# A change to a kernel

A Trainium2 kernel in Tile for eight cores. Each change is traced through the code before it is run; then its result is given, and at the end why.

## The inputs

From the reference program:

~~~python
kernel_name = 'mk_xattn_ffn_d1_seqx_r4_beda4d'
~~~

The reference program's inputs, by name, type and shape, before any split over the cores:

~~~text
x: bfloat16 [4, 512, 512]
ctx_1024: bfloat16 [4, 512, 256]
fside_BxSx2_0: bfloat16 [4, 512, 2]
L0_xattn_Wq: bfloat16 [512, 512]
L0_xattn_Wkv: bfloat16 [256, 1024]
L0_xattn_Wout: bfloat16 [512, 512]
L0_xattn_bout: bfloat16 [512]
L0_ffn_w1: bfloat16 [2048, 512]
L0_ffn_w2: bfloat16 [512, 2048]
L0_ffn_gamma: bfloat16 [512]
~~~

## The kernel

This version passes the check below.

~~~python
from contextlib import ExitStack
import ml_dtypes
import numpy as np
import concourse.bass as bass
import concourse.tile as tile
from concourse import mybir
from concourse.libnrt import PhysicalAddress, get_dma_mask_from_physical
F32 = mybir.dt.float32
F16 = mybir.dt.float16
BF = mybir.dt.bfloat16
ALU = mybir.AluOpType
ACT = mybir.ActivationFunctionType
AX = mybir.AxisListType
ENG = mybir.EngineType
MAGIC = 12582912.0
LIMIT = 240.0 * 240.0
GROUPS = [list(range(8))]
def input_shard_spec():
    b = ("core_a", "core_b")
    e = ("core_a", "core_b", "hbm")
    return {
        "x": (b, "hbm", None),
        "ctx_1024": (b, None, None),
        "fside_BxSx2_0": (b, None, None),
        "L0_ffn_w1": (e, None),
        "L0_ffn_w2": (None, e),
    }
def _consts():
    row = np.arange(128)
    bf = ml_dtypes.bfloat16
    f32c = np.zeros((128, 32), np.float32)
    f32c[:, 0:8] = np.tile(10000.0 ** (-np.arange(4) / 4.0) / (2 * np.pi), 2)[None, :]
    f32c[:, 8:12] = (row // 16 % 4)[:, None] == np.arange(4)[None, :]
    f32c[:, 12:20] = (row // 16)[:, None] == np.arange(8)[None, :]
    f32c[:, 20] = 1e-11
    sel = np.zeros((16, 2, 128), np.float32)
    d = row % 16
    sel[8 + d // 2, 0, row] = 1.0
    sel[d // 2, 1, row] = np.where(d % 2 == 0, -1.0, 1.0)
    return np.eye(128).astype(bf), f32c, sel.reshape(16, 256).astype(bf)
def kernel(tc, ins, outs):
    nc = tc.nc
    x, ctx, pos = ins["x"], ins["ctx_1024"], ins["fside_BxSx2_0"]
    Wq, Wkv, Wout = ins["L0_xattn_Wq"], ins["L0_xattn_Wkv"], ins["L0_xattn_Wout"]
    bout, w1, w2, gamma = ins["L0_xattn_bout"], ins["L0_ffn_w1"], ins["L0_ffn_w2"], ins["L0_ffn_gamma"]
    out = outs[0]
    identc, f32c, selc = _consts()
    seld = nc.inline_tensor(selc, name="selc")
    identd = nc.inline_tensor(identc, name="identc")
    f32d = nc.inline_tensor(f32c, name="f32c")
    V, P, S, T = nc.vector, nc.gpsimd, nc.scalar, nc.tensor
    with (
        tc.tile_pool(name="sb", bufs=1) as sb,
        tc.tile_pool(name="wk", bufs=2) as wk,
        tc.psum_pool(name="psq", bufs=2) as psq,
        tc.psum_pool(name="psu", bufs=1) as psu,
        tc.psum_pool(name="psm", bufs=1) as psm,
        ExitStack() as order_,
    ):
        every = {ENG.Activation, ENG.Pool, ENG.SP, ENG.DVE, ENG.PE}
        order_.enter_context(tc.manual_schedule(engines=every))
        def sbt(shape, dt, name):
            return sb.tile(shape, dt, name=name)
        once = {}
        def sb1(shape, dt, name):
            if name not in once:
                once[name] = sbt(shape, dt, name)
            return once[name]
        M = psm.tile([128, 512], F32, name="M")
        MK = [psm.tile([128, 512], F32, name=f"MK{i}") for i in range(2)]
        Ub = psu.tile([128, 512], F32, name="Ub")
        def mh(i, dt, n):
            return M[:, 256 * i : 256 * i + 256].bitcast(dt)[:, 0:n]
        ident = sbt([128, 128], BF, "ident")
        ident16 = sbt([128, 128], F16, "ident16")
        cst = sbt([128, 32], F32, "cst")
        sel = sbt([16, 256], BF, "sel")
        pos6 = sbt([128, 6, 2], BF, "pos6")
        xt = sbt([128, 2, 512], BF, "xt")
        ct = sbt([128, 4, 256], BF, "ct")
        wq = [sbt([128, 4, 256], BF, f"wq{i}") for i in range(2)]
        wk_ = [sbt([128, 2, 256], BF, f"wk_{i}") for i in range(2)]
        wv = sbt([128, 2, 512], BF, "wv")
        wo = sbt([128, 4, 512], BF, "wo")
        w1s = sbt([128, 2, 512], BF, "w1s")
        w2s = sbt([128, 4, 256], BF, "w2s")
        gam = sbt([128, 512], BF, "gam")
        bob = sbt([128, 512], BF, "bob")
        xb = sbt([128, 2, 512], BF, "xb")
        wkvv = Wkv.rearrange("(c p) f -> p c f", p=128)
        wqv = Wq.rearrange("(c p) f -> p c f", p=128)
        pid = S.partition_id()
        S.dma_start(out=pos6[:, 4:6, :], in_=pos[0, bass.ds((pid % 2) * 256, 256), :].rearrange("(p t) c -> p t c", t=2))
        D = nc.sync.dma_start
        D(out=xt[:], in_=x[0].rearrange("(p t) f -> p t f", t=2))
        D(out=cst[:], in_=f32d[:, :])
        D(out=pos6[:, 0:4, :], in_=pos[0].rearrange("(p t) c -> p t c", t=4))
        D(out=ct[:], in_=ctx[0].rearrange("(p t) f -> p t f", t=4))
        D(out=ident[:], in_=identd[:, :])
        D(out=sel[:], in_=seld[:, :])
        D(out=wk_[0][:], in_=wkvv[:, :, 0:256])
        D(out=wq[0][:], in_=wqv[:, :, 0:256])
        D(out=wv[:], in_=wkvv[:, :, 512:1024])
        D(out=wk_[1][:], in_=wkvv[:, :, 256:512])
        D(out=wq[1][:], in_=wqv[:, :, 256:512])
        D(out=w1s[:], in_=w1.rearrange("(c p) f -> p c f", p=128))
        D(out=w2s[:], in_=w2.rearrange("(c p) f -> p c f", p=128))
        D(out=wo[:], in_=Wout.rearrange("(c p) f -> p c f", p=128))
        D(out=bob[:], in_=bout[:].partition_broadcast(128))
        D(out=gam[:], in_=gamma[:].partition_broadcast(128))
        one = sbt([128, 1], F32, "one")
        junk = sbt([128, 512], BF, "junk")
        vaug = sbt([128, 4, 32, 18], BF, "vaug")
        onesf = sbt([128, 128], F32, "onesf")
        maskb = sbt([128, 8, 128], BF, "maskb")
        warm = sbt([128, 512], BF, "warm")
        V.memset(warm[:], 0.0)
        V.memset(one[:], 0.0)
        V.memset(vaug[:, :, :, 16], 1.0)
        V.memset(onesf[:], 1.0)
        S.activation(junk[:, 0:1], one[:], ACT.Sin)
        for _ in range(8):
            T.matmul(Ub[:], lhsT=warm[:, 0:128], rhs=warm[:], start=True, stop=True)
        st = sbt([128, 2, 6], F32, "st")
        mv = sbt([128, 2, 2], F32, "mv")
        I32 = mybir.dt.int32
        def rsqrt_steps(y, hv, var, eps):
            tmp = sb1([128, 2], F32, "rsqrt")[:, 0 : y.free_size()]
            yield V.tensor_scalar(hv, var, eps, 0.5, ALU.add, ALU.mult)
            yield V.tensor_scalar(y.bitcast(I32), hv.bitcast(I32), -0.5, float(0x5F3759DF - 2**22), ALU.mult, ALU.add)
            for _ in range(2):
                yield V.tensor_tensor(tmp, y, y, ALU.mult)
                yield V.tensor_tensor(tmp, tmp, hv, ALU.mult)
                yield V.scalar_tensor_tensor(y, tmp, 1.5, y, ALU.subtract, ALU.mult)
        def rsqrt(*a):
            for _ in rsqrt_steps(*a):
                pass
        hv = sbt([128, 2], F32, "hv")
        ys = sbt([128, 2], F32, "ys")
        xc = sbt([128, 2, 512], BF, "xc")
        for t in range(2):
            V.bn_stats(st[:, t, :], xt[:, t, :])
        for t in range(2):
            V.bn_aggr(mv[:, t, :], st[:, t, :])
        turns = sbt([128, 6, 2, 8], F32, "turns")
        rnd = sbt([128, 96], F32, "rnd")
        tab = sbt([128, 6, 16], BF, "tab")
        V.tensor_tensor(turns[:, :, 0, :].rearrange("p t (c j) -> p t c j", c=2), pos6[:].unsqueeze(3).to_broadcast([128, 6, 2, 4]),
                        cst[:, 0:8].rearrange("p (c j) -> p c j", c=2).unsqueeze(1).to_broadcast([128, 6, 2, 4]), ALU.mult)
        V.tensor_scalar(turns[:, :, 1, :], turns[:, :, 0, :], 0.25, None, ALU.add)
        tf = turns[:].rearrange("p t s d -> p (t s d)")
        V.tensor_scalar(rnd[:], tf, MAGIC, MAGIC, ALU.add, ALU.subtract)
        V.tensor_tensor(rnd[:], tf, rnd[:], ALU.subtract)
        rstd = rsqrt_steps(ys[:], hv[:], mv[:, :, 1], 1e-5)
        wks = [sbt([128, 2, 128], BF, "wks0")]
        wqs = [sbt([128, 4, 128], BF, "wqs0")]
        def swap(dst, src, g0, g1):
            a, b = 128 * (g0 % 2), 128 * (g0 % 2) + 128 * (g1 - g0)
            for i in range(2):
                P.tensor_copy(dst[g0 // 2][:, :, a + i : b : 2], src[g0 // 2][:, :, a + 1 - i : b : 2])
        kTa = sbt([128, 4, 512], BF, "kTa")
        qTa = sbt([128, 4, 256], BF, "qTa")
        qma = sbt([128, 32, 256], BF, "qma")
        kT = [kTa[:, g, :] for g in range(4)]
        qT = [qTa[:, g, :] for g in range(4)]
        qm = [qma[:, 8 * g : 8 * g + 8, :] for g in range(4)]
        def mul(nm, g, p, tb, s, n):
            hold[nm, g, s] = wk.tile([128, n], BF, name=f"m{nm}{s}")
            V.tensor_tensor(hold[nm, g, s][:], p, tb[:, s, :], ALU.mult)
        def kp(g, s):
            w = (wk_, wks)[s][g // 2]
            for c in range(2):
                T.matmul(MK[s][:], lhsT=w[:, c, 128 * (g % 2) : 128 * (g % 2) + 128], rhs=cT[:, c, :], start=c == 0, stop=c == 1)
        def km(g, s):
            mul("k", g, MK[s][:], tabk, s, 512)
        def ka(g):
            V.tensor_tensor(kT[g], hold["k", g, 0][:], hold["k", g, 1][:], ALU.add)
        def qp(g, s):
            w = (wq, wqs)[s][g // 2]
            for c in range(4):
                T.matmul(M[:, 256 * s : 256 * s + 256], lhsT=w[:, c, 128 * (g % 2) : 128 * (g % 2) + 128], rhs=xT[:, c, :], start=c == 0, stop=c == 3)
        def qm_(g, s):
            mul("q", g, M[:, 256 * s : 256 * s + 256], tabq, s, 256)
        def qa(g):
            V.tensor_tensor(qT[g], hold["q", g, 0][:], hold["q", g, 1][:], ALU.add)
        def mask(g, t, h0=0, h1=8, E=V):
            E.tensor_tensor(qm[g][:, h0:h1, 128 * t : 128 * t + 128],
                            qT[g][:, 128 * t : 128 * t + 128].unsqueeze(1).to_broadcast([128, h1 - h0, 128]), maskb[:, h0:h1, :], ALU.mult)
        hold, vps = {}, {}
        pairs = [i ^ 1 for i in range(32)]
        def kpc(g, c):
            T.matmul(MK[g % 2][:], lhsT=wk_[g // 2][:, c, 128 * (g % 2) : 128 * (g % 2) + 128], rhs=cT[:, c, :], start=c == 0, stop=c == 1)
        def qpc(g, c0, c1):
            for c in range(c0, c1):
                T.matmul(M[:, 0:256], lhsT=wq[g // 2][:, c, 128 * (g % 2) : 128 * (g % 2) + 128], rhs=xT[:, c, :], start=c == 0, stop=c == 3)
        def kmul(g, s):
            mul("k", g, MK[g % 2][:], tabk, s, 512)
        def qmul(g, s):
            mul("q", g, M[:, 0:256], tabq, s, 256)
        def shuf(nm, g, n):
            hold[nm, g, 2] = wk.tile([128, n], BF, name=f"m{nm}2")
            V.stream_shuffle(hold[nm, g, 2][:], hold[nm, g, 1][:], pairs)
        def sub(nm, g, dst):
            V.tensor_tensor(dst[g], hold[nm, g, 0][:], hold[nm, g, 2][:], ALU.subtract)
        def vp(t, a):
            for c in range(2):
                T.matmul(a, lhsT=cT[:, c, 128 * t : 128 * t + 128], rhs=wv[:, c, :], start=c == 0, stop=c == 1)
            vps[t] = a
        def vev(t, E):
            E(vaug[:, t, :, 0:16], vps[t].rearrange("p (h d) -> p h d", d=16))
        Lt, Pt, U = {}, {}, {}
        order = [(0, 0), (1, 0), (0, 1), (1, 1), (0, 2), (0, 3), (1, 2), (1, 3)]
        steps = [(t, g, kt) for t, g in order for kt in range(4)]
        def qk(s):
            t, g, kt = steps[s]
            L = psq.tile([128, 2, 512], F32, name="L")
            for i in range(2):
                T.matmul(L[:, i, :], lhsT=kT[g][:, 128 * kt : 128 * kt + 128],
                         rhs=qm[g][:, 4 * i : 4 * i + 4, 128 * t : 128 * t + 128], start=True, stop=True)
            Lt[s] = L
        def ex(s):
            p = wk.tile([128, 8, 128], BF, name="Pt", bufs=3)
            S.activation(p[:].rearrange("p h q -> p (h q)"), Lt[s][:].rearrange("p a b -> p (a b)"), ACT.Exp, scale=0.25)
            Pt[s] = p
        def av(s):
            t, g, kt = steps[s]
            if kt == 0:
                i = s // 4 % 2
                U[t, g] = Ub[:, 136 * i : 136 * i + 136].rearrange("p (h d) -> p h d", d=17)
            for h in range(8):
                T.matmul(U[t, g][:, h, :], lhsT=Pt[s][:, h, :], rhs=vaug[:, kt, 8 * g + h, 0:17],
                         start=(kt == 0 and h == 0), stop=kt == 3, skip_group_check=True)
        an = sbt([128, 2, 512], BF, "an")
        aT = sbt([128, 4, 256], BF, "aT")
        def norm(t, g):
            u = U[t, g]
            rc = wk.tile([128, 8], F32, name="rc")
            V.reciprocal(rc[:], u[:, :, 16])
            V.tensor_tensor(an[:, t, 128 * g : 128 * g + 128].rearrange("p (h d) -> p h d", d=16), u[:, :, 0:16],
                            rc[:].unsqueeze(2).to_broadcast([128, 8, 16]), ALU.mult)
        def atr(t, g0, g1):
            if (t, g0) == (1, 3):
                pt = Ub[:, 272:336].bitcast(BF).rearrange("p (g q) -> p g q", g=1)
            else:
                pt = mh(1, BF, 128 * (g1 - g0)).rearrange("p (g q) -> p g q", q=128)
            for g in range(g0, g1):
                T.transpose(pt[:, g - g0, :], an[:, t, 128 * g : 128 * g + 128], ident[:])
            hold["a"] = pt
        def aev(t, g0, g1):
            V.tensor_copy(aT[:, g0:g1, 128 * t : 128 * t + 128], hold["a"])
        blk = sbt([128, 8], BF, "blk")
        sqk = sbt([128, 4, 512], BF, "sqk")
        sqq = sbt([128, 4, 256], BF, "sqq")
        flag = sbt([1, 1], mybir.dt.int32, "flag")
        def sq(g):
            P.tensor_tensor(sqk[:, g, :], kT[g], kT[g], ALU.mult)
            P.tensor_tensor(sqq[:, g, :], qT[g], qT[g], ALU.mult)
        mx = sbt([128, 2], BF, "mx")
        mx2 = sbt([1, 2], F32, "mx2")
        def bound(i):
            if i == 0:
                for g in range(4):
                    for t in range(6):
                        src = sqk[:, g, 128 * t : 128 * t + 128] if t < 4 else sqq[:, g, 128 * (t - 4) : 128 * (t - 3)]
                        o = 32 * t + 8 * g
                        T.matmul(M[:, o : o + 8], lhsT=src, rhs=blk[:], start=True, stop=True)
            elif i == 1:
                V.tensor_reduce(mx[:, 0:1], M[:, 0:128], AX.X, ALU.max)
                V.tensor_reduce(mx[:, 1:2], M[:, 128:192], AX.X, ALU.max)
            elif i == 2:
                pt = mh(0, BF, 256)
                for j in range(2):
                    T.transpose(pt[0:1, 128 * j : 128 * j + 128], mx[:, j : j + 1], ident[:])
            else:
                V.tensor_reduce(mx2[:], mh(0, BF, 256)[0:1, :].rearrange("p (j q) -> p j q", j=2), AX.X, ALU.max)
                V.tensor_scalar(flag[:], mx2[:, 0:1], mx2[:, 1:2], LIMIT, ALU.mult, ALU.is_le)
        def with_max():
            fq = wk.tile([128, 256], BF, name="fq")
            fk = wk.tile([128, 512], BF, name="fk")
            fv = wk.tile([128, 4, 16], BF, name="fv")
            with tc.For_i(0, 32, 1) as h:
                V.tensor_copy(fq[:], qma[:, bass.ds(h, 1), :].rearrange("p o q -> p (o q)"))
                V.tensor_copy(fk[:], kTa[:, bass.ds(h // 8, 1), :].rearrange("p o k -> p (o k)"))
                V.tensor_copy(fv[:], vaug[:, :, bass.ds(h, 1), 0:16].rearrange("p k o d -> p k (o d)"))
                for t in range(2):
                    l = psq.tile([128, 512], F32, name="fl", tag="L")
                    T.matmul(l[:], lhsT=fq[:, 128 * t : 128 * t + 128], rhs=fk[:], start=True, stop=True)
                    nm = wk.tile([128, 1], F32, name="fnm")
                    sm = wk.tile([128, 1], F32, name="fsm")
                    rs = wk.tile([128, 1], F32, name="frs")
                    V.tensor_reduce(nm[:], l[:], AX.X, ALU.max)
                    V.tensor_scalar(nm[:], nm[:], -0.25, None, ALU.mult)
                    p = wk.tile([128, 512], BF, name="fp")
                    pT = wk.tile([128, 512], BF, name="fpT")
                    S.activation(p[:], l[:], ACT.Exp, bias=nm[:], scale=0.25, accum_out=sm[:])
                    pt = psq.tile([128, 512], BF, name="fpt", tag="L")
                    for k in range(4):
                        T.transpose(pt[:, 128 * k : 128 * k + 128], p[:, 128 * k : 128 * k + 128], ident[:])
                    V.tensor_copy(pT[:], pt[:])
                    u = M[:, 0:16]
                    for k in range(4):
                        T.matmul(u, lhsT=pT[:, 128 * k : 128 * k + 128], rhs=fv[:, k, :], start=k == 0, stop=k == 3)
                    V.reciprocal(rs[:], sm[:])
                    V.tensor_scalar(an[:, t, bass.ds(h * 16, 16)], u, rs[:], None, ALU.mult)
        W = {}
        ab = sbt([128, 2], F32, "ab")
        def wsum(i):
            w = (w1s if i == 0 else w2s)[:].rearrange("p a b -> p (a b)")
            V.tensor_reduce(ab[:, i : i + 1], w, AX.X, ALU.add, apply_absolute_value=True)
        def wgather():
            aball = sbt([128, 8, 2], F32, "aball")
            with tc.collective(replica_groups=GROUPS, shared_outs=[aball[:]], sems=1) as cc:
                (recv,) = cc.sems
                inc = cc.remote_dma_broadcast_einops(aball[:], ab[:], remote_sem=recv, repeat="R p f -> S p R f")
                cc.wait_inc(recv, inc, acquire=[aball[:]])
            W["aball"] = aball
        mean = sbt([128, 2], F32, "mean")
        mean127 = sbt([128, 2], F32, "mean127")
        sc = sbt([128, 2], F32, "sc")
        lim = sbt([128, 2, 2], F32, "lim")
        part = sbt([128, 2], F32, "part")
        def wpart():
            V.tensor_reduce(part[:], W["aball"][:].rearrange("p r f -> p f r"), AX.X, ALU.add)
        def wtot():
            T.matmul(M[:, 0:2], lhsT=onesf[:], rhs=part[:], start=True, stop=True)
        def wscale():
            V.tensor_scalar(mean[:], M[:, 0:2], 1.0 / (2048 * 512), 1e-5, ALU.mult, ALU.max)
            V.reciprocal(sc[:], mean[:])
            for j, f in enumerate((1.25, -1.25)):
                V.tensor_scalar(lim[:, j, :], mean[:], f, None, ALU.mult)
            V.tensor_scalar(mean127[:], mean[:], 1.0 / 127.0, None, ALU.mult)
        def wclip(i):
            w = (w1s if i == 0 else w2s)[:].rearrange("p a b -> p (a b)")
            W["c", i] = wk.tile([128, 1024], BF, name="wc", bufs=1)
            V.tensor_scalar(W["c", i][:], w, lim[:, 0, i : i + 1], lim[:, 1, i : i + 1], ALU.min, ALU.max)
        def wround(i):
            W["r", i] = wk.tile([128, 1024], F16, name="wr")
            V.tensor_scalar(W["r", i][:], W["c", i][:], sc[:, i : i + 1], 1536.0, ALU.mult, ALU.add)
            W["t", i] = sbt([128, 1024], BF, f"wt{i}")
        def wtr(i, h):
            pt = MK[h][:].bitcast(F16)[:, 0:512]
            r = W["r", i]
            for j in range(4):
                if i == 0:
                    c, o = 2 * h + j // 2, j % 2
                    src = r[:, 512 * o + 128 * c : 512 * o + 128 * c + 128]
                else:
                    src = r[:, 256 * j + 128 * h : 256 * j + 128 * h + 128]
                T.transpose(pt[:, 128 * j : 128 * j + 128], src, ident16[:])
        def wev(i, h):
            pt = MK[h][:].bitcast(F16)[:, 0:512]
            V.tensor_scalar(W["t", i][:, 512 * h : 512 * h + 512], pt, 1536.0, None, ALU.subtract)
        def wsend(i):
            ev = sbt([128, 8, 1024], BF, f"wt{i}all")
            with tc.collective(replica_groups=GROUPS, shared_outs=[ev[:]], sems=1) as cc:
                (recv,) = cc.sems
                inc = cc.remote_dma_broadcast_einops(ev[:], W["t", i][:], remote_sem=recv, repeat="R p f -> S p R f")
                cc.wait_inc(recv, inc, acquire=[ev[:]])
            W["all", i] = ev
        y2 = [sbt([128, 512], BF, f"y2{t}") for t in range(2)]
        F = {}
        def wouta(t):
            a = MK[t][:]
            T.matmul(a[:], lhsT=ident[:], rhs=xb[:, t, :], start=True, stop=False)
            F["y1p", t] = a
        def woutb(t, g):
            T.matmul(F["y1p", t][:], lhsT=aT[:, g, 128 * t : 128 * t + 128], rhs=wo[:, g, :], start=False, stop=g == 3 or (t, g) == (1, 2), skip_group_check=(t, g) == (1, 3))
        def ln2a(t):
            a = F["y1p", t]
            F["y1", t] = sb1([128, 512], F32, f"y1_{t}")
            s6 = sb1([128, 6], F32, f"s6{t}")
            m2 = sb1([128, 2], F32, f"m2v{t}")
            lv = sb1([128, 1], F32, f"lv{t}")
            sinv = sb1([128, 1], F32, f"sinv{t}")
            V.bn_stats(s6[:], a[:])
            V.bn_aggr(m2[:], s6[:])
            F["ln", t] = m2, lv, sinv
        def ln2s(t):
            m2, lv, sinv = F["ln", t]
            S.activation(lv[:], m2[:, 1:2], ACT.Ln, bias=cst[:, 20:21], scale=1.0 + 1e-6)
            S.activation(sinv[:], lv[:], ACT.Exp, scale=-0.5)
        def ln2g(t):
            a, m2 = F["y1p", t], F["ln", t][0]
            gz = sb1([128, 512], F32, f"gz{t}")
            am = sb1([128, 1], F32, f"am{t}")
            V.scalar_tensor_tensor(gz[:], a[:], m2[:, 0:1], gam[:], ALU.subtract, ALU.mult)
            V.tensor_reduce(am[:], gz[:], AX.X, ALU.max, apply_absolute_value=True)
            F["gz", t] = gz, am
        def ln2r(t):
            (gz, am), sinv = F["gz", t], F["ln", t][2]
            A = sb1([128, 1], F32, f"A{t}")
            rA = sb1([128, 1], F32, f"rA{t}")
            dq = sb1([128, 1], F32, f"dq{t}")
            V.tensor_scalar(A[:], am[:], sinv[:], 1e-5, ALU.mult, ALU.max)
            V.reciprocal(rA[:], A[:])
            V.scalar_tensor_tensor(rA[:], rA[:], 127.0, sinv[:], ALU.mult, ALU.mult)
            F["A", t] = A, rA, dq
        def ln2q(t):
            gz, (A, rA, dq) = F["gz", t][0], F["A", t]
            zq = sb1([128, 512], F16, f"zq{t}")
            V.tensor_scalar(zq[:], gz[:], rA[:], 1536.0, ALU.mult, ALU.add)
            V.tensor_scalar(dq[:], A[:], mean127[:, 0:1], None, ALU.mult)
            F["zq", t], F["dq", t] = zq, dq
        def y1keep(t):
            S.copy(F["y1", t][:], F["y1p", t])
        def ztr(t):
            F["zp", t] = mh(1, F16, 512).rearrange("p (c q) -> p c q", c=4)
            for c in range(4):
                T.transpose(F["zp", t][:, c, :], F["zq", t][:, 128 * c : 128 * c + 128], ident16[:])
        def zev(t):
            zT = sb1([128, 4, 128], BF, f"zT{t}")
            V.tensor_scalar(zT[:], F["zp", t], 1536.0, None, ALU.subtract)
            F["zT", t] = zT
            F["hh", t] = sb1([128, 2048], BF, f"hh{t}")
            F["hm", t] = sb1([128, 4], F32, f"hm{t}")
            F["hq", t] = sb1([128, 2048], F16, f"hq{t}")
            F["hT", t] = sb1([128, 16, 128], BF, f"hT{t}")
        def ffn1(t, b):
            w1v = W["all", 0][:].rearrange("p r (c o) -> p r c o", c=4)
            if b % 2 == 0:
                F["hp", t, b // 2] = psq.tile([128, 2, 512], F32, name="hp", tag="L")
            for c in range(4):
                T.matmul(F["hp", t, b // 2][:, b % 2, :], lhsT=F["zT", t][:, c, :], rhs=w1v[:, 2 * b : 2 * b + 2, c, :], start=c == 0, stop=c == 3)
        def hpiece(t, b):
            return F["hh", t][:, 512 * b : 512 * b + 512]
        def gelu(t, b):
            S.activation(hpiece(t, b), F["hp", t, b // 2][:, b % 2, :], ACT.Gelu, scale=F["dq", t][:])
        def hred(t, i):
            V.tensor_reduce(F["hm", t][:, i : i + 1], hpiece(t, i), AX.X, ALU.max, apply_absolute_value=True)
        def hscale(t):
            hm = F["hm", t]
            A2 = sbt([128, 1], F32, f"A2{t}")
            rA2 = sbt([128, 1], F32, f"rA2{t}")
            dq2 = sbt([128, 1], F32, f"dq2{t}")
            V.tensor_reduce(A2[:], hm[:], AX.X, ALU.max)
            V.tensor_scalar(A2[:], A2[:], 1.0 / 127.0, 1e-5 / 127.0, ALU.mult, ALU.max)
            V.reciprocal(rA2[:], A2[:])
            for b in range(4):
                V.tensor_scalar(F["hq", t][:, 512 * b : 512 * b + 512], hpiece(t, b), rA2[:], 1536.0, ALU.mult, ALU.add)
            V.tensor_scalar(dq2[:], A2[:], mean[:, 1:2], None, ALU.mult)
            F["dq2", t] = dq2
        def htr(t, j):
            pt = F["pth", t, j] = MK[j][:].bitcast(F16).rearrange("p (c q) -> p c q", q=128)
            for c in range(8):
                o = 128 * (8 * j + c)
                T.transpose(pt[:, c, :], F["hq", t][:, o : o + 128], ident16[:])
        def hev(t, j, c0=0, c1=8):
            src, dst = F["pth", t, j][:, c0:c1, :], F["hT", t][:, 8 * j + c0 : 8 * j + c1, :]
            if j == 0:
                S.activation(dst, src, ACT.Copy, bias=-1536.0)
            else:
                V.tensor_scalar(dst, src, 1536.0, None, ALU.subtract)
        def ffn2(acc, t, c0, c1, lo=0, hi=512):
            w2v = W["all", 1][:].rearrange("p r (c o) -> p r c o", c=2)
            for i in range(c0, c1):
                c = (i + 8) % 16
                T.matmul(acc, lhsT=F["hT", t][:, c, :], rhs=w2v[:, c // 2, c % 2, lo:hi], start=i == 0, stop=i == 15)
        def yout(acc, t, lo=0, hi=512):
            V.scalar_tensor_tensor(y2[t][:, lo:hi], acc, F["dq2", t][:], F["y1", t][:, lo:hi], ALU.mult, ALU.add)
        pieces = [(0, 0, 256), (0, 256, 512), (1, 0, 256), (1, 256, 512)]
        gall = [sbt([128, 8, hi - lo], BF, f"gall{i}") for i, (t, lo, hi) in enumerate(pieces)]
        def to_rank0(arm):
            base = arm.logical - arm.logical % 8
            pas = [p for p in map(PhysicalAddress.from_phys, range(arm.pa.phys // 8 * 8, arm.pa.phys // 8 * 8 + 8))]
            rank = {p.to_logical() - base: p for p in pas}
            return arm.logical % 8, rank, lambda r: get_dma_mask_from_physical(rank[r].phys, rank[0].phys)
        ov = out[:].flatten_outer_dims().rearrange("(r p t) f -> p r t f", r=8, t=2)
        def send(cc, i):
            t, lo, hi = pieces[i]
            whole, slot, src = gall[i][:], lambda r: gall[i][:, r, :], y2[t][:, lo:hi]
            for arm in tc.SwitchCoreId([ENG.Pool], n=128):
                me, rank, mask = to_rank0(arm)
                if me == 0:
                    cc.wait_entry_barrier(synchronizes=[whole])
                    cc.wait_inc(cc.sems[i], sum(mask(r).bit_count() for r in range(1, 8)), acquire=[whole])
                else:
                    cc.remote_dma(slot(me), src, remote_sem=cc.sems[i], pid=rank[0].pnc, routing_id=rank[0].rid, dma_engine_mask=mask(me))
        vc = V.tensor_copy
        P.memset(gall[0][:], 0.0)
        P.tensor_copy(maskb[:], cst[:, 12:20].unsqueeze(2).to_broadcast([128, 8, 128]))
        swap(wks, wk_, 0, 1)
        swap(wqs, wq, 0, 1)
        for t in range(2):
            P.tensor_tensor(xb[:, t, :], xt[:, t, :], bob[:], ALU.add)
        cT = sbt([128, 2, 512], BF, "cT")
        xT = sbt([128, 4, 256], BF, "xT")
        tabT = sbt([16, 6, 128], BF, "tabT")
        tabk = sbt([128, 2, 512], BF, "tabk")
        tabq = sbt([128, 2, 256], BF, "tabq")
        tabr = sbt([128, 2, 16], BF, "tabr")
        ptk = psq.tile([128, 2, 512], F32, name="ptab", tag="L")
        pc = psq.tile([128, 2, 512], F32, name="ptc", tag="L")
        px = Ub[:].bitcast(BF).rearrange("p (t c q) -> p t c q", t=2, c=4)
        pcb = pc[:].bitcast(BF)
        ptt = M[:].bitcast(BF)[0:16, 0:768].rearrange("p (t k) -> p t k", t=6)
        ptq = pc[:, :, 256:512]
        S.activation(tab[:].rearrange("p t d -> p (t d)"), rnd[:], ACT.Sin, scale=2 * np.pi)
        for c in range(2):
            for t in range(4):
                T.transpose(pcb[:, c, 128 * t : 128 * t + 128], ct[:, t, 128 * c : 128 * c + 128], ident[:])
        for t in range(4):
            T.transpose(ptt[:, t, :], tab[:, t, :], ident[:])
        S.copy(tabT[:, 0:4, :], ptt[:, 0:4, :])
        for c in range(2):
            vc(cT[:, c, :], pcb[:, c, 0:512])
            next(rstd)
        for t in range(2):
            V.tensor_scalar(xc[:, t, :], xt[:, t, :], mv[:, t, 0:1], None, ALU.subtract)
            next(rstd)
        kp(0, 0)
        for s in range(2):
            T.matmul(ptk[:, s, :], lhsT=sel[:, 128 * s : 128 * s + 128], rhs=tabT[:, 0:4, :], start=True, stop=True)
        for s in range(2):
            S.copy(tabk[:, s, :], ptk[:, s, :])
        for t in range(2):
            for c in range(4):
                T.transpose(px[:, t, c, :], xc[:, t, 128 * c : 128 * c + 128], ident[:])
        for _ in rstd:
            pass
        for t in range(2):
            V.tensor_scalar(tabr[:, t, :], tab[:, 4 + t, :], ys[:, t : t + 1], None, ALU.mult)
        kp(0, 1)
        for t in range(2):
            T.transpose(ptt[:, 4 + t, :], tabr[:, t, :], ident[:])
        vc(xT[:, :, 0:128], px[:, 0])
        vc(xT[:, :, 128:256], px[:, 1])
        S.copy(tabT[:, 4:6, :], ptt[:, 4:6, :])
        va = psq.tile([128, 2, 512], F32, name="va", tag="L")
        vp(0, va[:, 0, :])
        km(0, 0)
        km(0, 1)
        for s in range(2):
            T.matmul(ptq[:, s, :], lhsT=sel[:, 128 * s : 128 * s + 128], rhs=tabT[:, 4:6, :], start=True, stop=True)
        qp(0, 0)
        qp(0, 1)
        vp(1, va[:, 1, :])
        S.copy(tabq[:], ptq)
        S.preload_act_table_set("natural_log_exp_and_others")
        ka(0)
        for s in range(2):
            qm_(0, s)
        qa(0)
        mask(0, 0, 0, 4)
        mask(0, 0, 4, 8)
        for t in range(2):
            vp(2 + t, MK[t][:])
            vev(t, S.copy)
        qk(0)
        qk(1)
        qpc(1, 0, 4)
        vev(2, vc)
        mask(0, 1)
        vev(3, vc)
        V.tensor_copy(blk[:], cst[:, 12:20])
        V.tensor_copy(ident16[:], ident[:])
        def chain(g, k, q, m0, m1):
            return [*((k + c, L(kpc, g, c)) for c in range(2)), (k + 2, L(kmul, g, 0)), (k + 2, L(kmul, g, 1)), (k + 3, L(shuf, "k", g, 512)), (k + 3, L(sub, "k", g, kT)),
                    (q, L(qpc, g, 0, 2)), (q + 1, L(qpc, g, 2, 4)), (q + 2, L(qmul, g, 0)), (q + 2, L(qmul, g, 1)), (q + 3, L(shuf, "q", g, 256)), (q + 3, L(sub, "q", g, qT)),
                    (m0, L(mask, g, 0)), (m1, L(mask, g, 1)), (m1, L(sq, g))]
        L = lambda f, *a: (lambda: f(*a))
        work = [
            (0, L(kpc, 1, 0)), (0, L(qmul, 1, 0)), (0, L(qmul, 1, 1)), (0, L(shuf, "q", 1, 256)), (0, L(sub, "q", 1, qT)),
            (1, L(kpc, 1, 1)), (1, L(kmul, 1, 0)), (1, L(kmul, 1, 1)), (2, L(shuf, "k", 1, 512)), (2, L(sub, "k", 1, kT)),
            (3, L(mask, 1, 0)), (4, L(mask, 1, 1)), (4, L(sq, 0)), (4, L(sq, 1)),
            *((s, L(norm, *order[s // 4 - 1])) for s in range(4, 32, 4)),
            (3, L(wsum, 0)), (4, L(wsum, 1)), (4, wgather),
            *chain(2, 4, 6, 9, 12),
            *chain(3, 8, 10, 13, 16),
            (8, wpart), (8, wtot), (8, wscale),
            (11, L(wclip, 0)), (12, L(wround, 0)), (13, L(wclip, 1)), (14, L(wround, 1)),
            (14, L(wtr, 0, 0)), (15, L(wtr, 0, 1)), (15, L(wev, 0, 0)), (16, L(wev, 0, 1)), (16, L(wsend, 0)),
            (17, L(wtr, 1, 0)), (18, L(wtr, 1, 1)), (18, L(wev, 1, 0)), (19, L(wev, 1, 1)), (19, L(wsend, 1)),
            (20, L(bound, 0)), (21, L(bound, 1)), (21, L(bound, 2)), (22, L(bound, 3)),
            (21, L(atr, 0, 0, 3)), (21, L(aev, 0, 0, 3)), (22, L(wouta, 0)), (23, L(woutb, 0, 0)), (24, L(woutb, 0, 1)), (24, L(woutb, 0, 2)),
            (25, L(atr, 0, 3, 4)), (25, L(aev, 0, 3, 4)), (26, L(woutb, 0, 3)), (26, L(atr, 1, 0, 2)), (27, L(aev, 1, 0, 2)),
            (27, L(ln2a, 0)), (28, L(wouta, 1)), (28, L(ln2g, 0)), (29, L(woutb, 1, 0)), (29, L(atr, 1, 2, 3)), (30, L(aev, 1, 2, 3)),
            (30, L(woutb, 1, 1)), (31, L(woutb, 1, 2)), (31, L(ln2r, 0)),
        ]
        for s in range(32):
            if s == 31:
                ln2s(0)
            ex(s)
            if s + 2 < 32:
                qk(s + 2)
            av(s)
            for at, f in work:
                if at == s:
                    f()
        for g_ in gall[1:]:
            P.memset(g_[:], 0.0)
        norm(1, 3)
        ln2q(0)
        safe = nc.values_load(flag[:], min_val=0, max_val=1)
        with tc.If(safe == 0, preferred_fallthrough_block=False):
            with_max()
            for t in range(2):
                atr(t, 0, 3 + (t == 0))
                aev(t, 0, 3 + (t == 0))
                wouta(t)
                for g in range(3 + (t == 0)):
                    woutb(t, g)
            ln2a(0)
            ln2s(0)
            ln2g(0)
            ln2r(0)
            ln2q(0)
        y1keep(0)
        ztr(0)
        zev(0)
        with tc.collective(replica_groups=GROUPS, shared_outs=[g_[:] for g_ in gall], sems=4) as cc:
            atr(1, 3, 4)
            aev(1, 3, 4)
            woutb(1, 3)
            ln2a(1)
            ln2s(1)
            y1keep(1)
            S.activation(junk[:, 0:1], one[:], ACT.Gelu)
            for b in range(4):
                ffn1(0, b)
            for b in range(4):
                gelu(0, b)
            ln2g(1)
            ln2r(1)
            ln2q(1)
            ztr(1)
            hred(0, 0)
            zev(1)
            for b in range(1, 4):
                hred(0, b)
            hscale(0)
            for j in range(2):
                for b in range(2 * j, 2 * j + 2):
                    ffn1(1, b)
                for b in range(2 * j, 2 * j + 2):
                    gelu(1, b)
            for b in range(3):
                hred(1, b)
            for j in (1, 0):
                htr(0, j)
            hev(0, 1, 0, 4)
            hev(0, 1, 4, 8)
            hev(0, 0, 0, 4)
            hev(0, 0, 4, 8)
            hred(1, 3)
            hscale(1)
            ffn2(Ub[:], 0, 0, 16)
            yout(Ub[:], 0)
            send(cc, 0)
            send(cc, 1)
            for j in (1, 0):
                htr(1, j)
            hev(1, 1, 0, 4)
            hev(1, 1, 4, 8)
            hev(1, 0, 0, 4)
            hev(1, 0, 4, 8)
            acc = [M[:, 0:256], psq.tile([128, 256], F32, name="acc", tag="L")[:]]
            for h in range(2):
                ffn2(acc[h], 1, 0, 16, 256 * h, 256 * h + 256)
                yout(acc[h], 1, 256 * h, 256 * h + 256)
                send(cc, 2 + h)
        for i, (t, lo, hi) in enumerate(pieces):
            if lo == 0 and t == 0:
                D(out=ov[:, 0, 0], in_=y2[0][:])
            elif t == 1:
                D(out=ov[:, 0, 1, lo:hi], in_=y2[1][:, lo:hi])
            D(out=ov[:, 1:8, t, lo:hi], in_=gall[i][:, 1:8])
~~~

## The check

Each version is built for the chip and then run in the instruction-level simulator with its race detector on. The run must end, and the outputs must be finite and agree with the reference within bounds. A version can fail by a data race, a semaphore race, a deadlock, NaN or inf, wrong values, a read of memory that it has not written, or a refusal by the build. The simulator fills memory that was never written with NaN and refuses most reads of bytes that still belong to an earlier tile. Tile gives a tile its slot at its first write; tiles of one tag take their slots in the order in which the code first writes them, while other ready work may be reordered; a deadlock over slots is found when the kernel is built.

## Change 1, to the kernel above

~~~diff
--- before.py
+++ after.py
@@ -109,6 +109,7 @@
         D(out=bob[:], in_=bout[:].partition_broadcast(128))
         D(out=gam[:], in_=gamma[:].partition_broadcast(128))
         one = sbt([128, 1], F32, "one")
+        blk = sbt([128, 8], BF, "blk")
         junk = sbt([128, 512], BF, "junk")
         vaug = sbt([128, 4, 32, 18], BF, "vaug")
         onesf = sbt([128, 128], F32, "onesf")
@@ -248,7 +249,6 @@
             hold["a"] = pt
         def aev(t, g0, g1):
             V.tensor_copy(aT[:, g0:g1, 128 * t : 128 * t + 128], hold["a"])
-        blk = sbt([128, 8], BF, "blk")
         sqk = sbt([128, 4, 512], BF, "sqk")
         sqq = sbt([128, 4, 256], BF, "sqq")
         flag = sbt([1, 1], mybir.dt.int32, "flag")
@@ -331,8 +331,8 @@
             V.tensor_scalar(mean127[:], mean[:], 1.0 / 127.0, None, ALU.mult)
         def wclip(i):
             w = (w1s if i == 0 else w2s)[:].rearrange("p a b -> p (a b)")
-            W["c", i] = wk.tile([128, 1024], BF, name="wc", bufs=1)
-            V.tensor_scalar(W["c", i][:], w, lim[:, 0, i : i + 1], lim[:, 1, i : i + 1], ALU.min, ALU.max)
+            W["c", i] = wk.tile([128, 1024], BF, name="wc")
+            P.tensor_scalar(W["c", i][:], w, lim[:, 0, i : i + 1], lim[:, 1, i : i + 1], ALU.min, ALU.max)
         def wround(i):
             W["r", i] = wk.tile([128, 1024], F16, name="wr")
             V.tensor_scalar(W["r", i][:], W["c", i][:], sc[:, i : i + 1], 1536.0, ALU.mult, ALU.add)
@@ -476,10 +476,11 @@
                 else:
                     cc.remote_dma(slot(me), src, remote_sem=cc.sems[i], pid=rank[0].pnc, routing_id=rank[0].rid, dma_engine_mask=mask(me))
         vc = V.tensor_copy
-        P.memset(gall[0][:], 0.0)
         P.tensor_copy(maskb[:], cst[:, 12:20].unsqueeze(2).to_broadcast([128, 8, 128]))
         swap(wks, wk_, 0, 1)
         swap(wqs, wq, 0, 1)
+        P.tensor_copy(blk[:], cst[:, 12:20])
+        P.tensor_copy(ident16[:], ident[:])
         for t in range(2):
             P.tensor_tensor(xb[:, t, :], xt[:, t, :], bob[:], ALU.add)
         cT = sbt([128, 2, 512], BF, "cT")
@@ -547,30 +548,27 @@
             vev(t, S.copy)
         qk(0)
         qk(1)
+        for t in range(2, 4):
+            vev(t, S.copy)
         qpc(1, 0, 4)
-        vev(2, vc)
         mask(0, 1)
-        vev(3, vc)
-        V.tensor_copy(blk[:], cst[:, 12:20])
-        V.tensor_copy(ident16[:], ident[:])
-        def chain(g, k, q, m0, m1):
+        def chain(g, k, q, m0, m1, E):
             return [*((k + c, L(kpc, g, c)) for c in range(2)), (k + 2, L(kmul, g, 0)), (k + 2, L(kmul, g, 1)), (k + 3, L(shuf, "k", g, 512)), (k + 3, L(sub, "k", g, kT)),
                     (q, L(qpc, g, 0, 2)), (q + 1, L(qpc, g, 2, 4)), (q + 2, L(qmul, g, 0)), (q + 2, L(qmul, g, 1)), (q + 3, L(shuf, "q", g, 256)), (q + 3, L(sub, "q", g, qT)),
-                    (m0, L(mask, g, 0)), (m1, L(mask, g, 1)), (m1, L(sq, g))]
+                    (m0, L(mask, g, 0)), (m1, L(mask, g, 1, 0, 8, E)), (m1, L(sq, g))]
         L = lambda f, *a: (lambda: f(*a))
         work = [
+            *((s, L(norm, *order[s // 4 - 1])) for s in range(4, 32, 4)),
             (0, L(kpc, 1, 0)), (0, L(qmul, 1, 0)), (0, L(qmul, 1, 1)), (0, L(shuf, "q", 1, 256)), (0, L(sub, "q", 1, qT)),
             (1, L(kpc, 1, 1)), (1, L(kmul, 1, 0)), (1, L(kmul, 1, 1)), (2, L(shuf, "k", 1, 512)), (2, L(sub, "k", 1, kT)),
-            (3, L(mask, 1, 0)), (4, L(mask, 1, 1)), (4, L(sq, 0)), (4, L(sq, 1)),
-            *((s, L(norm, *order[s // 4 - 1])) for s in range(4, 32, 4)),
-            (3, L(wsum, 0)), (4, L(wsum, 1)), (4, wgather),
-            *chain(2, 4, 6, 9, 12),
-            *chain(3, 8, 10, 13, 16),
-            (8, wpart), (8, wtot), (8, wscale),
-            (11, L(wclip, 0)), (12, L(wround, 0)), (13, L(wclip, 1)), (14, L(wround, 1)),
-            (14, L(wtr, 0, 0)), (15, L(wtr, 0, 1)), (15, L(wev, 0, 0)), (16, L(wev, 0, 1)), (16, L(wsend, 0)),
-            (17, L(wtr, 1, 0)), (18, L(wtr, 1, 1)), (18, L(wev, 1, 0)), (19, L(wev, 1, 1)), (19, L(wsend, 1)),
-            (20, L(bound, 0)), (21, L(bound, 1)), (21, L(bound, 2)), (22, L(bound, 3)),
+            (3, L(mask, 1, 0)), (4, L(sq, 0)), (4, L(sq, 1)),
+            (4, L(wsum, 0)), (5, L(wsum, 1)), (5, wgather), (6, L(mask, 1, 1)),
+            *chain(2, 4, 6, 10, 11, P),
+            (11, wpart), (13, wtot), (13, wscale), (13, L(wclip, 0)), (13, L(wclip, 1)), (14, L(wround, 0)), (15, L(wround, 1)),
+            *chain(3, 9, 11, 14, 17, P),
+            (16, L(wtr, 0, 0)), (17, L(wtr, 0, 1)), (17, L(wev, 0, 0)), (18, L(wev, 0, 1)), (18, L(wsend, 0)),
+            (18, L(wtr, 1, 0)), (19, L(wtr, 1, 1)), (19, L(wev, 1, 0)), (20, L(wev, 1, 1)), (20, L(wsend, 1)),
+            (24, L(bound, 0)), (25, L(bound, 1)), (26, L(bound, 2)), (27, L(bound, 3)),
             (21, L(atr, 0, 0, 3)), (21, L(aev, 0, 0, 3)), (22, L(wouta, 0)), (23, L(woutb, 0, 0)), (24, L(woutb, 0, 1)), (24, L(woutb, 0, 2)),
             (25, L(atr, 0, 3, 4)), (25, L(aev, 0, 3, 4)), (26, L(woutb, 0, 3)), (26, L(atr, 1, 0, 2)), (27, L(aev, 1, 0, 2)),
             (27, L(ln2a, 0)), (28, L(wouta, 1)), (28, L(ln2g, 0)), (29, L(woutb, 1, 0)), (29, L(atr, 1, 2, 3)), (30, L(aev, 1, 2, 3)),
@@ -586,8 +584,6 @@
             for at, f in work:
                 if at == s:
                     f()
-        for g_ in gall[1:]:
-            P.memset(g_[:], 0.0)
         norm(1, 3)
         ln2q(0)
         safe = nc.values_load(flag[:], min_val=0, max_val=1)
~~~

### Trace

1. The diff, hunk by hunk.
   - `blk` is declared earlier.
   - `wclip` moves from V to P, and tag `wc` goes from 1 slot to 2.
   - `P.memset(gall[0][:], 0.0)` is removed. The `blk` and `ident16` copies move to P, after the swaps.
   - `vev(2)` and `vev(3)` move to S. `chain` gains an engine `E` for the t=1 mask.
   - The `work` list is rearranged: `norm` first, `wsum`, `wgather`, `wpart`, `wtot`, `wscale`, `wclip` and the transposes later, `chain(3)` at 9, 11, 14, 17, and `bound` at 24 to 27. PSUM banks M, MK0 and MK1 are touched.
   - The memsets of `gall[1:]` are removed.

2. `blk` and `ident16`. Are they written before their readers? `P.tensor_copy(blk[:], cst[:, 12:20])` and `P.tensor_copy(ident16[:], ident[:])` read only DMA-filled SBUF tiles. The first reader of `ident16` is `wtr(0,0)` at step 16, and that of `blk` is `bound(0)` at 24. Both tiles keep their names, and the writes come earlier in the code, so Tile orders them. Closed.

3. `wclip` on Pool. The operands are `w1s`/`w2s`, `lim` and `wc`, all in SBUF; the Trainium skill's PSUM page bars GpSimd only from PSUM. Both `lim` columns are fp32 [128,1]. With two `wc` slots, both clips at 13 can precede the rounds at 14 and 15. `lim` comes from `wscale`, listed before the clips at 13. Closed.

4. `vev(2)` and `vev(3)` on S. They read MK[0] and MK[1], filled by `vp(2)` and `vp(3)`. MK[1] is next overwritten by `kpc(1,0)` at step 0, later in the code, so the write after read is tracked. `av(2)` and `av(3)` need the values later. Closed.

5. Masks on P. `mask(2,1)` at 11 writes `qm[2]` columns 128:256. Its first use is `order[6]=(1,2)`, steps 24 to 27, whose `qk(24)` is issued at s=22. `mask(3,1)` at 17 serves steps 28 on, with `qk(28)` at s=26. `mask(1,1)` at 6 serves `order[3]=(1,1)`, steps 12 on, with `qk(12)` at s=10. `mask(2,0)` at 10 precedes `qk(16)` at s=14, and `mask(3,0)` at 14 precedes `qk(20)` at s=18. All sources are SBUF. Closed.

6. MK banks. `chain(3)` writes MK[1] at 9 and 10, and `kmul` reads it at 11. `wtr(0,0)` and `wtr(0,1)` use MK[0] and MK[1] at 16 and 17; `wev(0,0)` at 17 precedes `wtr(1,0)` at 18. `wev(0,1)` at 18 precedes `wtr(1,1)` at 19. `wev(1,*)` end at 20, before `wouta(0)` at 22. Nothing is overwritten before it is read.

7. Bank M. Does `wtot` meet a live q projection? It writes with `T.matmul(M[:, 0:2], lhsT=onesf[:], rhs=part[:], start=True, stop=True)`. For `chain(2)`, q=6: `qpc` at 6 and 7, `qmul` at 8, done before 13. For `chain(3, 9, 11, 14, 17, P)`, q=11: `qpc(3,0,2)` at 11, `qpc(3,2,4)` at 12, `qmul(3,0)` and `qmul(3,1)` at q+2=13. The loop is `for at, f in work: if at == s: f()`, so at s=13 the list order decides. The line `(11, wpart), (13, wtot), (13, wscale), ...` stands above `*chain(3, ...)`. At 13 the order is therefore `wtot`, `wscale`, both `wclip`, then `qmul(3,0)`, `qmul(3,1)`.

8. Consequence in M. After step 12, M[:,0:256] holds the finished projection of group 3, columns being the 256 queries. `wtot` then replaces columns 0 and 1 on all 128 partitions, since `onesf` has 128 columns. `qmul` reads `M[:, 0:256]` afterwards. Tile orders these accesses by trace order, so there is no race, only a clobber. In the earlier version `wtot` was at 8, below `chain(2)`'s `qmul` at 8, and `chain(3)`'s `qpc` started at 10, so M was free.

9. Size of the damage. `wscale` divides the totals by 2048·512, so each total is 1048576 times a mean weight magnitude. A mean of a few hundredths gives tens of thousands in both columns. `qmul` multiplies these by `tabq`, and `sub` writes `qT[3]`. `mask(3,0)` carries columns 0 and 1, queries of t=0, into `qm[3]`.

10. Follow to `ex`. `order[5]=(0,3)` is steps 20 to 23. `qk(20)` forms 16-term dots of such q with k of ordinary size, in the thousands or more and of both signs. `S.activation(..., ACT.Exp, scale=0.25)` has no maximum subtraction, so arguments above about 88 overflow fp32 to inf. In `av`, inf meets values of both signs and gives inf minus inf, NaN. `norm(0,3)` at 24 writes NaN into `an`.

11. Does the fallback remove it? `sq(3)` squares the huge q, `bound` reports a product over `LIMIT`, `flag` is 0, and `with_max` recomputes `an` with a maximum subtracted. That runs after the loop, so inf and NaN have already turned up on the way. The recomputed rows for those two queries are finite but still built on corrupt q.

12. `bound` at 24 to 27. It uses M[:,0:192] and then `mh(0)`; `atr` uses `mh(1)`, M[:,256:]. `bound(1)` reads at 25 before `bound(2)` writes at 26. Tile serializes the bank. Closed.

13. The `gall` memsets. Who writes `gall` on cores 1 to 7? In `send`, non-zero ranks only issue `cc.remote_dma(slot(me), src, ... pid=rank[0].pnc ...)`, which lands on rank 0. Yet `D(out=ov[:, 1:8, t, lo:hi], in_=gall[i][:, 1:8])` runs on every core, outside any switch. With the zero fills gone, cores 1 to 7 read bytes nobody wrote when they store `gall` to their own `out`. On rank 0, slots 1 to 7 all arrive before `acquire`. This is a second fault, met at the very end.

14. Forecast. Two faults stand: the clobber of M at step 13, certain on every schedule, and the unwritten `gall` on seven cores. The first is met earlier, yielding inf from the exp around step 20 and NaN after it. The second could be reported as an unwritten read. If inf on the way were tolerated and only rank 0 compared, the wrong q would appear as wrong values. NaN or inf is the likeliest first report.

Verdict before the run: it produces NaN or inf (chance of passing: 3 in 100).

### Result

The version produced NaN or inf.

~~~text
concourse.bass_interp.WorkerFailure: Worker process crashed during simulation: 1 (exit code 1), 2 (exit code 1), 3 (exit code 1), 4 (exit code 1), 5 (exit code 1), 6 (exit code 1), 7 (exit code 1), 8 (exit code 1)
Worker 1 raised bass_rust.NonfiniteError: dt.float32@L_679_set:[[1024, 128], [1, 1024]]_acted has 912 nonfinite elements, 0.69580078125%
(The other workers' errors are in this exception's `raised`, and on stderr.)
~~~

## Trying a fix

Steps 7 to 10 found it: `wtot` overwrites two query columns before `qmul(3, 0)`. The message's `_acted` tile `L` has 912 nonfinite elements of 131072, within the 2048 that two queries spoil over 8 heads and 128 keys. Step 13's missing `gall` fills are mended too.

~~~diff
--- before.py
+++ after.py
@@ -565,6 +565,6 @@
             (4, L(wsum, 0)), (5, L(wsum, 1)), (5, wgather), (6, L(mask, 1, 1)),
             *chain(2, 4, 6, 10, 11, P),
+            *chain(3, 9, 11, 14, 17, P),
             (11, wpart), (13, wtot), (13, wscale), (13, L(wclip, 0)), (13, L(wclip, 1)), (14, L(wround, 0)), (15, L(wround, 1)),
-            *chain(3, 9, 11, 14, 17, P),
             (16, L(wtr, 0, 0)), (17, L(wtr, 0, 1)), (17, L(wev, 0, 0)), (18, L(wev, 0, 1)), (18, L(wsend, 0)),
             (18, L(wtr, 1, 0)), (19, L(wtr, 1, 1)), (19, L(wev, 1, 0)), (20, L(wev, 1, 1)), (20, L(wsend, 1)),
@@ -585,4 +585,6 @@
                 if at == s:
                     f()
+        for g_ in gall:
+            P.memset(g_[:], 0.0)
         norm(1, 3)
         ln2q(0)
~~~

At step 13 both `qmul(3, ...)` reads now precede `wtot`, and no later q projection uses `M`. `wscale` still precedes the clips and rounds. The four fills after the loop give cores 1 to 7 finite bytes to copy and precede the collective whose entry barrier guards rank 0. No tile or slot is added. The remaining risk is a fault in the Pool moves that the overflow hid, which seems small. Chance of passing: 88 in 100.

The patched version passed the check.

The run confirms that with `chain(3, ...)` listed above the `wtot` line nonfinite values no longer arise; the patched version was not run on a chip. This cures the overwrite by reordering entries within step 13, and `wtot` now waits for both `qmul(3, ...)` reads. The `gall` fills take back one part of the change, with `gall[0]` now filled after the loop. No run tested the fills alone, so their need is not proven.

## Why change 1 failed

The rule is trace order on one PSUM tile, and it comes from the code: entries with equal `at` run in list order, and Tile keeps that order even when it destroys a value still needed. Before the change, `wtot` at 8 came after the group 2 `qmul`s and before `qpc` at 10.

A chip would be harmed: the same program order overwrites the projection, and `with_max` reads the corrupted `qma` too (not run).

The trace in hindsight. The forecast before the first run was right. Step 7 decided it, by list order within s=13, and steps 8 to 10 followed the two columns to the exp. Step 1 has a false detail: it lists `wclip` among the entries moved later, but only `wclip(0)` moves, from 11, while `wclip(1)` stays at 13. The size of the totals in step 9 rested on a guess at the mean weight magnitude, and the NaN in `av` of step 10 was not reached in any run shown. The second fault of step 13, unwritten `gall` slots on seven cores, was not reached either; the patched version restores the zero fills before the sends and the reads, so no run shows what their absence does.

To carry over. When work entries that share a PSUM region are rescheduled, keep every other writer out of the span from a value's first write to its last read, by step and, at an equal step, by list order; a tracked order prevents the race but not the overwrite.
